# A change to a kernel

A Trainium2 kernel in raw Bass. Each change is traced through the code before it is run; then its result is given, and at the end why.

## The inputs

From the reference program:

~~~python
kernel_name = 'mk_conv_seq_d2_conv_nchw64_4b49e2'
~~~

The reference program's inputs, by name, type and shape:

~~~text
x: float32 [8, 64, 128, 128]
L0_conv_Wq: float32 [64, 64]
L0_conv_bq: float32 [64]
L0_conv_Wk: float32 [64, 64]
L0_conv_bk: float32 [64]
L0_conv_dw0: float32 [64, 1, 5, 1]
L0_conv_bdw0: float32 [64]
L0_conv_pw0: float32 [64, 64]
L0_conv_bpw0: float32 [64]
L0_conv_g0: float32 [64]
L0_conv_be0: float32 [64]
L0_conv_dw1: float32 [64, 1, 1, 5]
L0_conv_bdw1: float32 [64]
L0_conv_pw1: float32 [64, 64]
L0_conv_bpw1: float32 [64]
L0_conv_g1: float32 [64]
L0_conv_be1: float32 [64]
L0_conv_Wh: float32 [64, 128]
L0_conv_bh: float32 [64]
L0_conv_Wo: float32 [64, 64]
L0_conv_bo: float32 [64]
L0_conv_Wp: float32 [64, 64]
L0_conv_bp: float32 [64]
L0_conv_gn: float32 [64]
L0_conv_bn_: float32 [64]
L1_conv_in_proj_w: float32 [256, 64]
L1_conv_conv_w: float32 [128, 4]
L1_conv_conv_b: float32 [128]
L1_conv_x_proj_w: float32 [36, 128]
L1_conv_dt_proj_w: float32 [128, 4]
L1_conv_dt_proj_b: float32 [128]
L1_conv_A_log: float32 [128, 16]
L1_conv_D: float32 [128]
L1_conv_out_proj_w: float32 [64, 128]
L1_conv_proj_w: float32 [64, 64]
L1_conv_proj_b: float32 [64]
L1_conv_ln_g: float32 [64]
L1_conv_ln_b: float32 [64]
~~~

## The kernel

This version passes the check below. Parts that the changes do not touch are left out, as marked.

~~~python
from contextlib import ExitStack
import numpy as np
import concourse.bass as bass
from concourse import mybir
F32 = mybir.dt.float32
BF16 = mybir.dt.bfloat16
ALU = mybir.AluOpType
ACT = mybir.ActivationFunctionType
AX = mybir.AxisListType
LN_EXP = "natural_log_exp_and_others"
P = 128
B, C, H, W = 8, 64, 128, 128
HP, WP = H // 2, W // 2
N = HP * WP
TB = 512
NQ = N // TB
KT = N // P
MAX_ROW_T = 20
PADH = HP + 4
D = 128
S = 16
TAPS = 4
EPS = 1e-5
INV_STD = float(1.0 / np.sqrt(1.0 + 1e-5))
TILES = B * H * W // TB
TPI = TILES // B
PAIRS = TPI // 2
HEAD = 64
TAIL = 576
LAYOUT = [
# ... lines 31 to 44 left out
NCOL = _o
def operand(tile, name):
    o, r, c = AT[name]
    return tile[0:r, o:o + c]
def attention_phase(nc, x, small, sel, zn):
    with ExitStack() as ctx:
        def sb(name, shape, dt=F32):
            return ctx.enter_context(nc.sbuf_tensor(name, shape, dt))
        def psum(name):
            return ctx.enter_context(nc.psum_tensor(name, [P, TB], F32))
        def sem(name):
            return ctx.enter_context(nc.semaphore(name))
# ... lines 57 to 61 left out
        xb = sb("xb", [P, PADH * WP])
        xv = xb[0:64, :].rearrange("p (h w) -> p h w", w=WP)
        xh = xb[64:128, :].rearrange("p (h w) -> p h w", w=WP + 4)
        yc = sb("yc", [P, N])
        yg = sb("yg", [P, N])
        tg = sb("tg", [P, N])
        kf = sb("kf", [P, N])
        qf = sb("qf", [P, N])
        ka = sb("ka", [P, N], BF16)
        qh = sb("qh", [P, N], BF16)
        qm = sb("qm", [P, N], BF16)
        v = sb("v", [P, KT, C + 1])
        sg = sb("sg", [P, TB])
        kb = sb("kb", [P, TB])
        prob = [sb(f"prob{i}", [P, TB]) for i in range(3)]
        mpart = sb("mpart", [P, 32])
        mq = sb("mq", [P, 4])
        osb = sb("osb", [P, TB])
# ... lines 80 to 88 left out
        gsum = sb("gsum", [P, 1])
        gapf = sb("gapf", [P, 1])
        dwq = sb("dwq", [P, 5])
        woq = sb("woq", [64, 64])
# ... lines 93 to 95 left out
        wc = sb("wc", [P, P])
        bqq = sb("bqq", [P, 2])
        st = [psum(f"st{i}") for i in range(2)]
        s1 = [psum(f"s1{i}") for i in range(2)]
# ... lines 100 to 102 left out
        vb = psum("vb")
        zt = zb[:, 0:4 * (C + 1)].rearrange("p (q c) -> p q c", c=C + 1)
# ... lines 105 to 108 left out
        pool_passed = sem("a_pool_passed")
        zeroed = sem("zeroed")
        x_in = [sem(f"x_in{i}") for i in range(2)]
        rows_added = sem("rows_added")
        pooled = [sem(f"pooled{i}") for i in range(2)]
        conv_step = sem("conv_step")
        conv_done = sem("conv_done")
        setup_v = sem("setup_v")
        setup_p = sem("setup_p")
        setup_a = sem("setup_a")
        gap_v = sem("gap_v")
        tg_ready = sem("tg_ready")
        q_mm = sem("q_mm")
        k_mm = sem("k_mm")
        sig_done = sem("sig_done")
        kb_done = sem("kb_done")
        kf_done = sem("kf_done")
        kh_done = sem("kh_done")
        ka_done = sem("ka_done")
        v_mm = sem("v_mm")
        v_done = sem("v_done")
        gelu_done = sem("gelu_done")
        ph_mm = sem("ph_mm")
        qf_done = sem("qf_done")
        qh_done = sem("qh_done")
        qm_done = sem("qm_done")
        krow = sem("krow")
# ... lines 136 to 143 left out
        o_done = sem("o_done")
        zt_mm = sem("zt_mm")
        z_step = sem("z_step")
        var_done = sem("var_done")
        ln_step = sem("ln_step")
# ... lines 149 to 153 left out
        def _(sp):
            sp.dma_start(wt[:, :], small).then_inc(small_in, 16)
            sp.wait_ge(zeroed, 3)
            sp.dma_start(zn[0:HEAD, :], zeros[0:HEAD, :]).then_inc(pads_out, 16)
            for i in range(TAIL // 64):
                o = HEAD + B * N + 64 * i
                sp.dma_start(zn[o:o + 64, :], zeros[0:64, :]).then_inc(pads_out, 16)
            def load_x(b, first):
                with sp.Fori(0, 4) as c2:
                    for s in range(2):
                        sp.wait_ge(pooled[s], (b * 4 + c2) * 2)
                        for h in range(2):
                            sp.dma_start(xin[s][64 * h:64 * h + 64, :, :].rearrange("p h w -> p (h w)"),
                                         x[b, :, bass.ds((c2 * 2 + s) * 2048, 2048)]).then_inc(x_in[s], 16)
            def store_zn(b):
                with sp.Fori(0, NQ // 2) as j2:
                    for s in range(2):
                        sp.wait_ge(zn_ready[s], b * (NQ // 2) + j2 + 1)
                        dst = zn[bass.ds(HEAD + b * N + (j2 * 2 + s) * TB, TB), :]
                        sp.dma_start(dst.rearrange("(q p) c -> p q c", p=P),
                                     znb[s][:, :, :]).then_inc(zn_out[s], 16)
            load_x(0, True)
            with sp.Fori(0, B - 1) as b:
                load_x(b + 1, False)
                store_zn(b)
            store_zn(B - 1)
            for s in range(2):
                sp.wait_ge(zn_out[s], 16 * B * NQ // 2)
            sp.wait_ge(pads_out, 16 * (1 + TAIL // 64))
        @block.gpsimd
        def _(pool):
            pool.memset(zeros[:, :], 0.0).then_inc(zeroed, 1)
            pool.memset(xb[:, :], 0.0).then_inc(zeroed, 1)
            pool.memset(v[:, :, C:C + 1], 1.0).then_inc(zeroed, 1)
            pool.wait_ge(zeroed, 3)
            with pool.Fori(0, B) as b:
                pool.wait_ge(v_mm, b * 4)
                pool.wait_ge(tg_ready, b * 2)
                pool.wait_ge(conv_done, b * 2)
                pool.sem_inc(pool_passed, 1)
                with pool.Fori(0, 4) as c2:
                    for s in range(2):
                        c = c2 * 2 + s
                        pool.wait_ge(x_in[s], (b * 4 + c2 + 1) * 32)
                        pool.wait_ge(pooled[1 - s], (b * 4 + c2 + s) * 2)
                        pool.tensor_tensor(rowsum[:, :, :], xin[s][:, 0:16:2, :], xin[s][:, 1:16:2, :],
                                           ALU.add).then_inc(rows_added, 1)
                        pool.wait_ge(rows_added, (b * 4 + c2) * 2 + s + 1)
                        pool.tensor_tensor(xv[:, bass.ds(2 + c * 8, 8), :], rowsum[0:64, :, 0:W:2],
                                           rowsum[0:64, :, 1:W:2], ALU.add).then_inc(pooled[s], 1)
                        pool.tensor_tensor(xh[:, bass.ds(c * 8, 8), 2:2 + WP], rowsum[64:128, :, 0:W:2],
                                           rowsum[64:128, :, 1:W:2], ALU.add).then_inc(pooled[s], 1)
        @block.vector
        def _(dve):
            dve.wait_ge(small_in, 16)
            dve.tensor_scalar(dwq[:, :], w("dw"), 0.25, None, ALU.mult).then_inc(setup_v, 1)
            dve.tensor_scalar(woq[:, :], w("woT"), 0.25, None, ALU.mult).then_inc(setup_v, 1)
            for i in range(2):
                dve.tensor_scalar(sbr[:, i:i + 1], w(f"g{i}"), INV_STD, None, ALU.mult).then_inc(setup_v, 1)
            dve.wait_ge(setup_v, 4)
            for i in range(2):
                dve.tensor_scalar(pws[:, i, :], w(f"pw{i}"), sbr[:, i:i + 1], None, ALU.mult).then_inc(setup_v, 1)
            for i in range(2):
                dve.scalar_tensor_tensor(tbr[:, i, 0:1], w(f"bpw{i}"), sbr[:, i:i + 1], w(f"be{i}"),
                                         ALU.mult, ALU.add).then_inc(setup_v, 1)
            dve.wait_ge(setup_p, 2)
            dve.tensor_scalar(wc[:, :], st[0][:, 0:P], C ** -0.5, None, ALU.mult).then_inc(setup_v, 1)
            dve.tensor_scalar(bqq[:, 0:1], st[1][:, 0:1], w("bh"), C ** -0.5, ALU.add, ALU.mult).then_inc(setup_v, 1)
            def convolutions(b):
                yv = yc[0:64, :].rearrange("p (h w) -> p h w", w=WP)
                yh = yc[64:128, :].rearrange("p (h w) -> p h w", w=WP)
                for k in range(5):
                    iv = xv[:, k:k + HP, :]
                    ih = xh[:, :, k:k + WP]
                    if k == 0:
                        dve.wait_ge(gelu_done, b * NQ)
                        dve.tensor_scalar(yv, iv, dwq[0:64, k:k + 1], None, ALU.mult).then_inc(conv_step, 1)
                        dve.tensor_scalar(yh, ih, dwq[64:128, k:k + 1], None, ALU.mult).then_inc(conv_step, 1)
                    else:
                        done = conv_done if k == 4 else conv_step
                        dve.wait_ge(conv_step, b * 8 + 2 * k)
                        dve.scalar_tensor_tensor(yv, iv, dwq[0:64, k:k + 1], yv, ALU.mult,
                                                 ALU.add).then_inc(done, 1)
                        dve.scalar_tensor_tensor(yh, ih, dwq[64:128, k:k + 1], yh, ALU.mult,
                                                 ALU.add).then_inc(done, 1)
            def maxima(g):
                for t in range(32):
                    dve.wait_ge(s1_mm, g * 32 + t + 1)
                    dve.tensor_reduce(mpart[:, t:t + 1], s1[t % 2][:, :], AX.X, ALU.max).then_inc(s1_max, 1)
                    if t % 8 == 7:
                        qb = t // 8
                        dve.wait_ge(s1_max, g * 32 + t + 1)
                        if t == 7:
                            dve.wait_ge(mrow_mm, g)
                        dve.tensor_reduce(mq[:, qb:qb + 1], mpart[:, t - 7:t + 1], AX.X,
                                          ALU.max).then_inc(mq_done, 1)
            def normalise(b, j2, s):
                g = b * NQ + j2 * 2 + s
                dve.wait_ge(zt_mm, g + 1)
                dve.reciprocal(rden[:, :], zt[:, :, C]).then_inc(z_step, 1)
                dve.wait_ge(z_step, g * 9 + 1)
                for qb in range(4):
                    vq = v[:, bass.ds((j2 * 2 + s) * 4 + qb, 1), 0:C].rearrange("p a c -> p (a c)")
                    dve.scalar_tensor_tensor(z[:, qb, :], zt[:, qb, 0:C], rden[:, qb:qb + 1], vq,
                                             ALU.mult, ALU.add).then_inc(z_step, 1)
                for qb in range(4):
                    dve.wait_ge(z_step, g * 9 + 2 + qb)
                    dve.bn_stats(stats[:, qb, :], z[:, qb, :]).then_inc(z_step, 1)
                dve.wait_ge(z_step, g * 9 + 9)
                dve.sem_inc(dve_passed, 1)
                for qb in range(4):
                    dve.bn_aggr(mv[:, qb, :], stats[:, qb, :]).then_inc(var_done, 1)
                dve.wait_ge(rstd_done, g + 1)
                dve.wait_ge(var_done, g * 4 + 4)
                for qb in range(4):
                    dve.tensor_scalar(zn1[:, qb, :], z[:, qb, :], mv[:, qb, 0:1], rstd[:, qb:qb + 1],
                                      ALU.subtract, ALU.mult).then_inc(ln_step, 1)
                dve.wait_ge(ln_step, g * 5 + 4)
                dve.tensor_tensor(zn2[:, :, :], zn1[:, :, :], w("gn").unsqueeze(1).broadcast_to([P, 4, C]),
                                  ALU.mult).then_inc(ln_step, 1)
                dve.wait_ge(ln_step, g * 5 + 5)
                dve.wait_ge(zn_out[s], (b * (NQ // 2) + j2) * 16)
                dve.tensor_tensor(znb[s][:, :, :], zn2[:, :, :], w("bn").unsqueeze(1).broadcast_to([P, 4, C]),
                                  ALU.add).then_inc(zn_ready[s], 1)
            with dve.Fori(0, B) as b:
                for s in range(2):
                    dve.wait_ge(pooled[s], (b + 1) * 8)
                dve.tensor_reduce(gsum[0:64, :], xv[:, 2:2 + HP, :], AX.XY, ALU.add).then_inc(gap_v, 1)
                dve.tensor_reduce(gsum[64:128, :], xh[:, :, 2:2 + WP], AX.XY, ALU.add).then_inc(gap_v, 1)
                dve.wait_ge(gap_v, b * 3 + 2)
                dve.tensor_scalar(gapf[:, :], gsum[:, :], 1.0 / (16 * N), None, ALU.mult).then_inc(gap_v, 1)
                convolutions(b)
                with dve.Fori(0, NQ) as ch:
                    g = b * NQ + ch
                    cols = bass.ds(ch * TB, TB)
                    dve.wait_ge(sig_done, g + 1)
                    dve.wait_ge(k_mm, g + 1)
                    dve.scalar_tensor_tensor(kb[:, :], st[1][:, :], w("bk"), sg[:, :], ALU.add,
                                             ALU.mult).then_inc(kb_done, 1)
                    dve.wait_ge(kb_done, g + 1)
                    dve.tensor_tensor(kf[:, cols], kb[:, :], tg[:, cols], ALU.add).then_inc(kf_done, 1)
                    dve.wait_ge(kh_done, g + 1)
                    dve.tensor_tensor(ka[64:128, cols], kf[64:128, cols], ka[64:128, cols],
                                      ALU.subtract).then_inc(ka_done, 1)
                dve.wait_ge(ka_done, (b + 1) * NQ)
                dve.memset(kf[64:65, :], 1.0).then_inc(krow, 1)
                with dve.Fori(0, 4) as c:
                    dve.wait_ge(v_mm, b * 4 + c + 1)
                    dve.tensor_tensor(v[:, bass.ds(c * 8, 8), 0:C], vb[:, :].rearrange("p (t c) -> p t c", c=C),
                                      w("bo").unsqueeze(1).broadcast_to([P, 8, C]), ALU.add).then_inc(v_done, 1)
                with dve.Fori(0, NQ) as ch:
                    g = b * NQ + ch
                    cols = bass.ds(ch * TB, TB)
                    dve.wait_ge(qh_done, g + 1)
                    dve.tensor_tensor(qm[:, cols], qf[:, cols], qh[:, cols], ALU.subtract).then_inc(qm_done, 1)
                maxima(b * NQ)
                with dve.Fori(0, NQ // 2 - 1) as j2:
                    for s in range(2):
                        maxima(b * NQ + j2 * 2 + s + 1)
                        normalise(b, j2, s)
                maxima(b * NQ + NQ - 1)
                normalise(b, NQ // 2 - 1, 0)
                normalise(b, NQ // 2 - 1, 1)
        @block.scalar
        def _(act):
            def exps(g, next_cols):
                for t in range(KT):
                    if t == MAX_ROW_T and next_cols is not None:
                        max_row(g + 1, next_cols)
                    act.wait_ge(st_mm, g * KT + t + 1)
                    if t >= 3:
                        act.wait_ge(pv_mm, g * KT + t - 2)
                    act.activation(prob[t % 3][:, :], st[t % 2][:, :], ACT.Exp).then_inc(exp_done, 1)
            def max_row(g, cols):
                act.wait_ge(mrow_mm, g + 1)
                act.mul(qf[64:65, cols], rb[0:1, :], -1.0).then_inc(mrow_done, 1)
            def outputs(g):
                act.wait_ge(pv_mm, (g + 1) * KT)
                act.copy(osb[0:C + 1, :], ob[0:C + 1, :]).then_inc(o_done, 1)
            def rstds(g):
                act.wait_ge(var_done, g * 4 + 4)
                act.activation(lnv[:, :], mv[:, :, 1], ACT.Ln, bias=w("eps")).then_inc(setup_a, 1)
                act.wait_ge(setup_a, g + 1)
                act.activation(rstd[:, :], lnv[:, :], ACT.Exp, scale=-0.5).then_inc(rstd_done, 1)
            act.wait_ge(small_in, 16)
            with act.Fori(0, B) as b:
                act.wait_ge(gap_v, b * 3 + 3)
                tv = tg[0:64, :].rearrange("p (h w) -> p h w", w=WP)
                th = tg[64:128, :].rearrange("p (h w) -> p h w", w=WP)
                act.wait_ge(kf_done, b * NQ)
                act.activation(tv, xv[:, 2:2 + HP, :], ACT.Copy, scale=gapf[0:64, :]).then_inc(tg_ready, 1)
                act.activation(th, xh[:, :, 2:2 + WP], ACT.Copy, scale=gapf[64:128, :]).then_inc(tg_ready, 1)
                with act.Fori(0, NQ) as ch:
                    g = b * NQ + ch
                    cols = bass.ds(ch * TB, TB)
                    act.wait_ge(q_mm, g + 1)
                    act.wait_ge(kb_done, g)
                    act.activation(sg[:, :], st[0][:, :], ACT.Sigmoid, bias=w("bq")).then_inc(sig_done, 1)
                    act.wait_ge(kf_done, g + 1)
                    act.copy(ka[:, cols], kf[:, cols]).then_inc(kh_done, 1)
                act.wait_ge(conv_done, b * 2 + 2)
                act.wait_ge(ph_mm, b * NQ)
                with act.Fori(0, NQ) as ch:
                    cols = bass.ds(ch * TB, TB)
                    act.activation(yg[:, cols], yc[:, cols], ACT.Gelu, bias=w("bdw")).then_inc(gelu_done, 1)
                act.wait_ge(setup_v, 10)
                with act.Fori(0, NQ) as ch:
                    g = b * NQ + ch
                    cols = bass.ds(ch * TB, TB)
                    act.wait_ge(ph_mm, g + 1)
                    act.activation(qf[:, cols], s1[0][:, :], ACT.Identity, bias=bqq[:, 0:1]).then_inc(qf_done, 1)
                    act.wait_ge(qf_done, g + 1)
                    act.copy(qh[:, cols], qf[:, cols]).then_inc(qh_done, 1)
                act.preload_act_table_set(LN_EXP)
                act.wait_ge(qm_done, (b + 1) * NQ)
                max_row(b * NQ, slice(0, TB))
                with act.Fori(0, NQ - 1) as j:
                    g = b * NQ + j
                    exps(g, bass.ds((j + 1) * TB, TB))
                    outputs(g)
                    rstds(g)
                g = b * NQ + NQ - 1
                exps(g, None)
                outputs(g)
                rstds(g)
        @block.tensor
        def _(pe):
            pe.wait_ge(small_in, 16)
            pe.wait_ge(setup_v, 8)
            for i in range(2):
                mm = pe.matmul(st[0][64 * i:64 * i + 64, 0:P], pws[:, i, :], w(f"whT{i}"), start=True, stop=True)
            mm.then_inc(setup_p, 1)
            for i in range(2):
                mm = pe.matmul(st[1][:, 0:1], w(f"whT{i}"), tbr[:, i, 0:1], start=(i == 0), stop=(i == 1))
            mm.then_inc(setup_p, 1)
            pe.wait_ge(setup_v, 10)
            def score_block(t, j):
                qb, kc = t // 8, t % 8
                q = bass.ds(j * TB + qb * P, P)
                keys = ka[:, kc * TB:kc * TB + TB]
                pe.matmul(s1[t % 2][:, :], qh[:, q], keys, start=True, stop=False)
                pe.matmul(s1[t % 2][:, :], qm[:, q], keys, start=False, stop=True).then_inc(s1_mm, 1)
            def maxima_blocks(g, j, t):
                pe.wait_ge(s1_max, g * 32 + t - 1) if t >= 2 else pe.wait_ge(s1_max, g * 32)
                score_block(t, j)
            def max_rows(g):
                pe.wait_ge(mq_done, g * 4 + 4)
                pe.wait_ge(mrow_done, g)
                for qb in range(4):
                    mm = pe.matmul(rb[0:1, qb * P:qb * P + P], mq[:, qb:qb + 1], w("ident"),
                                   start=True, stop=True)
                mm.then_inc(mrow_mm, 1)
            def chunk(g, j, ahead):
                pe.wait_ge(mrow_done, g + 1)
                q = qf[0:C + 1, bass.ds(j * TB, TB)]
                for t in range(KT + 2):
                    if t < KT:
                        if t >= 2:
                            pe.wait_ge(exp_done, g * KT + t - 1)
                        pe.matmul(st[t % 2][:, :], kf[0:C + 1, t * P:t * P + P], q,
                                  start=True, stop=True).then_inc(st_mm, 1)
                    if ahead and t < KT // 2:
                        for u in (2 * t, 2 * t + 1):
                            maxima_blocks(g + 1, j + 1, u)
                    if ahead and t == MAX_ROW_T - 2:
                        max_rows(g + 1)
                    if t >= 2:
                        k = t - 2
                        if k == 0:
                            pe.wait_ge(o_done, g)
                        pe.wait_ge(exp_done, g * KT + k + 1)
                        pe.matmul(ob[0:C + 1, :], v[:, k, :], prob[k % 3][:, :], start=(k == 0),
                                  stop=(k == KT - 1)).then_inc(pv_mm, 1)
                pe.wait_ge(o_done, g + 1)
                pe.wait_ge(ln_step, g * 5)
                for qb in range(4):
                    mm = pe.matmul(zt[:, qb, :], osb[0:C + 1, qb * P:qb * P + P], w("wpX"), start=True, stop=True)
                mm.then_inc(zt_mm, 1)
            with pe.Fori(0, B) as b:
                pe.wait_ge(tg_ready, b * 2 + 2)
                pe.sem_inc(pe_passed, 1)
                with pe.Fori(0, NQ) as ch:
                    g = b * NQ + ch
                    cols = bass.ds(ch * TB, TB)
                    pe.wait_ge(sig_done, g)
                    pe.sem_inc(pe_passed, 1)
                    pe.matmul(st[0][:, :], w("wqT"), tg[0:64, cols], start=True, stop=True).then_inc(q_mm, 1)
                    pe.wait_ge(kb_done, g)
                    pe.sem_inc(pe_passed, 1)
                    pe.matmul(st[1][:, :], w("wkT"), tg[0:64, cols], start=True, stop=True).then_inc(k_mm, 1)
                pe.wait_ge(zt_mm, b * NQ)
                for c in range(4):
                    pe.wait_ge(v_done, b * 4 + c)
                    for t in range(8):
                        kt = c * 8 + t
                        mm = pe.matmul(vb[:, t * C:t * C + C], xb[0:64, 2 * WP + kt * P:2 * WP + kt * P + P],
                                       woq[:, :], start=True, stop=True)
                    mm.then_inc(v_mm, 1)
                with pe.Fori(0, NQ) as ch:
                    g = b * NQ + ch
                    pe.wait_ge(gelu_done, g + 1)
                    pe.wait_ge(qf_done, g)
                    pe.matmul(s1[0][:, :], wc[:, :], yg[:, bass.ds(ch * TB, TB)], start=True,
                              stop=True).then_inc(ph_mm, 1)
                pe.wait_ge(qm_done, (b + 1) * NQ)
                pe.wait_ge(krow, b + 1)
                pe.wait_ge(v_done, b * 4 + 4)
                for t in range(32):
                    maxima_blocks(b * NQ, 0, t)
                max_rows(b * NQ)
                with pe.Fori(0, NQ - 1) as j:
                    chunk(b * NQ + j, j, True)
                chunk(b * NQ + NQ - 1, NQ - 1, False)
K = 14
LEAD = 4
LAG = 2
def mamba_phase(nc, zn, small, sel, out):
    with ExitStack() as ctx:
        def sb(name, shape, dt=F32):
            return ctx.enter_context(nc.sbuf_tensor(name, shape, dt))
        def psum(name):
            return ctx.enter_context(nc.psum_tensor(name, [P, TB], F32))
        def sem(name):
            return ctx.enter_context(nc.semaphore(name))
# ... lines 478 to 497 left out
        rest = sb("rest", [96, TB])
# ... lines 499 to 526 left out
        pool_passed = sem("m_pool_passed")
# ... lines 528 to 540 left out
        v_mm = sem("m_v_mm")
# ... lines 542 to 576 left out
        def _(sp):
            sp.dma_start(wt[:, :], small).then_inc(small_in, 16)
            sp.dma_start(selb[:, :, :].rearrange("p n m -> p (n m)"), sel).then_inc(small_in, 16)
            def load(tau, par):
                for k in range(3):
                    sp.dma_start(zw[par][:, k, :], zn[bass.ds(HEAD + tau * P + 64 * (k - 1), P), :])\
                      .then_inc(zw_in[par], 16)
            sp.sem_inc(out_dma[1], 16)
            load(0, 0)
            load(1, 1)
            for tau in (2, 3):
                sp.wait_ge(zr_done, 2 * tau - 2)
                load(tau, tau % 2)
            with sp.Fori(0, B) as b:
                with sp.Fori(0, PAIRS) as i:
                    for s in range(2):
                        g = b * TPI + i * 2 + s
                        sp.wait_ge(zr_done, g * 2 + 6)
                        load(g + 4, s)
                        sp.wait_ge(add_done, g + 2)
                        sp.dma_start(out[b, :, bass.ds((i * 2 + s) * TB, TB)], ot[s][:, :])\
                          .then_inc(out_dma[s], 16)
            for s in range(2):
                sp.wait_ge(out_dma[s], 16 * (TILES // 2 + s))
            for s in range(2):
                sp.wait_ge(zw_in[s], 48 * (TILES // 2 + 2))
        @block.gpsimd
        def _(pool):
            def prep(n, tau, par, first):
                if n == 9:
                    pool.wait_ge(tv_done, tau + 1)
                    pool.wait_ge(dl_done, tau)
                    pool.tensor_tensor(cv[:, :], ev[:, :], tv[:, :], ALU.subtract).then_inc(cv_done, 1)
                    pool.wait_ge(cv_done, tau + 1)
                    pool.wait_ge(lv_done, tau + 1)
                    pool.tensor_tensor(l2[:, :], lv[:, :], cv[:, :], ALU.add).then_inc(l2_done, 1)
            def post(n, g, s, k):
                if n == 7:
                    residual(g, 1 - s, k)
            def residual(g, par, k):
                pool.wait_ge(so_done, g + 1)
                pool.wait_ge(ures_done, g)
                pool.wait_ge(out_dma[par], k * 16)
                pool.tensor_tensor(ot[par][:, :], so[:, :], ures[par][:, :], ALU.add).then_inc(add_done, 1)
            def step(n, g, first):
                c = g * S + n
                pool.wait_ge(scan_done, c + 1)
                pool.wait_ge(cc_done, c + 1)
                if not first or n >= 4:
                    pool.wait_ge(sum_mm, c - 3)
                pool.tensor_tensor(pr[:, n % 4, :], h[:, n, :], cc[:, n % 8, :], ALU.mult).then_inc(prod_done, 1)
            for n in range(K):
                prep(n, 0, 0, True)
            for n in range(K):
                step(n, 0, True)
                prep(n, 1, 1, True)
            with pool.Fori(0, B) as b:
                with pool.Fori(0, PAIRS) as i:
                    for s in range(2):
                        g = b * TPI + i * 2 + s
                        for n in range(K, S):
                            step(n, g, False)
                        for n in range(K):
                            step(n, g + 1, False)
                            post(n, g, s, b * PAIRS + i)
                            prep(n, g + 2, s, False)
            residual(TILES, 1, TILES // 2)
        @block.vector
        def _(dve):
# ... lines 646 to 648 left out
            dve.wait_ge(small_in, 32)
            dve.tensor_tensor(tapw[:, 0, :], w("inT")[:, 0:P], w("tapA"), ALU.mult).then_inc(ini_v, 1)
            dve.tensor_tensor(tapw[:, 1, :], w("inT")[:, 0:P], w("tapB"), ALU.mult).then_inc(ini_v, 1)
            dve.wait_ge(ini_a, 1)
            dve.tensor_scalar(a[:, :], aexp[:, :], -1.0, None, ALU.mult).then_inc(ini_v, 1)
            dve.wait_ge(ini_p, 3)
            dve.tensor_copy(wdl[:, :], bbank[0][:, 0:P]).then_inc(ini_v, 1)
# ... lines 656 to 659 left out
            def row_weights(tau, par, k, m):
                dve.wait_ge(zw_in[par], (k + 1) * 48)
                dve.wait_ge(u_mm, tau)
                for r in range(2):
                    dve.tensor_tensor(zr[:, 2 * r:2 * r + 2, :, :],
                                      zw[par][:, r:r + 2, :].unsqueeze(2).broadcast_to([P, 2, 2, C]),
                                      rowW[:, m, 2 * r:2 * r + 2].unsqueeze(2).unsqueeze(3)
                                      .broadcast_to([P, 2, 2, C]), ALU.mult).then_inc(zr_done, 1)
            def prep(n, tau, par, k, m, first):
                if n == 1:
# ... lines 670 to 679 left out
                if n == 8:
# ... lines 681 to 684 left out
                    dve.wait_ge(cv_done, tau)
                    dve.tensor_scalar(tv[:, :], ev[:, :], 1.0, -1.0, ALU.add, ALU.add).then_inc(tv_done, 1)
                if n == 10:
                    dve.wait_ge(mid_done, tau + 1)
                    dve.tensor_tensor(bcs[par][32:64, :], rest[32:64, :], bcs[par][32:64, :], ALU.subtract)\
                       .then_inc(bcs_done, 1)
                if n == 11:
                    dve.wait_ge(rv_done, tau + 1)
                    dve.wait_ge(l2_done, tau + 1)
                    if not first:
                        dve.wait_ge(da_done, (tau - 1) * S)
                    dve.tensor_tensor(dl[par][:, :], l2[:, :], rv[:, :], ALU.add).then_inc(dl_done, 1)
                    dve.wait_ge(dl_done, tau + 1)
                    dve.wait_ge(xc_done, tau + 1)
                    dve.tensor_tensor(du[par][:, :], dl[par][:, :], xc[par][:, :], ALU.mult).then_inc(du_done, 1)
                if n == 13:
                    row_weights(tau + 1, 1 - par, k + par, m + 1)
            def post(n, g, s):
# ... lines 703 to 706 left out
                if n == 2:
                    dve.wait_ge(sum_mm, (g + 1) * S)
                    dve.scalar_tensor_tensor(ya[:, :], xc[s][:, :], w("Dv"), ybank[:, :], ALU.mult,
                                             ALU.add).then_inc(ya_done, 1)
                    dve.wait_ge(ya_done, g + 1)
                    dve.wait_ge(pc_mm, g)
                    dve.tensor_tensor(yb[:, :], ya[:, :], sz[s][:, :], ALU.mult).then_inc(yb_done, 1)
                if n == 12:
                    dve.wait_ge(rs_done, g + 1)
                    dve.wait_ge(so_done, g + 1)
                    dve.scalar_tensor_tensor(qn[:, :], pbank[0:64, :], pbc[:, :], rs[:, :], ALU.add,
                                             ALU.mult).then_inc(qn_done, 1)
            def inputs(n, g, par, first):
                if not first or n >= 4:
                    dve.wait_ge(scan_done, g * S + n - 3)
                dve.wait_ge(bb_mm, g * S + n + 1)
                if n == 0:
                    dve.wait_ge(du_done, g + 1)
                dve.tensor_tensor(db[:, n % 4, :], bbank[n % 2][:, :], du[par][:, :], ALU.mult)\
                   .then_inc(db_done, 1)
            def step(n, g, par, first, fresh):
# ... lines 728 to 736 left out
                dve.tensor_tensor_scan(h[:, n, :], da[:, n % 8, :], db[:, n % 4, :], h[:, n, TB - 1:TB],
                                       ALU.mult, ALU.add).then_inc(scan_done, 1)
            row_weights(0, 0, 0, 0)
            for n in range(K):
# ... lines 741 to 756 left out
        def _(act):
# ... lines 758 to 761 left out
            def prep(n, tau, par, first):
                if n == 2:
# ... lines 764 to 766 left out
                    if not first:
                        act.wait_ge(hist_done, tau * 2)
                    act.copy(u2[par][0:64, 2:2 + TB], ubank[0:64, :]).then_inc(u2_done, 1)
                    act.copy(u2[par][64:128, 3:3 + TB], ubank[64:128, :]).then_inc(u2_done, 1)
                if n == 4:
                    act.wait_ge(conv_mm, tau + 1)
                    if not first:
                        act.wait_ge(ya_done, tau - 1)
                    act.activation(xc[par][:, :], vbank[:, :], ACT.Silu, bias=w("convb")).then_inc(xc_done, 1)
                    act.wait_ge(z_mm, tau + 1)
                    if not first:
# ... lines 778 to 782 left out
                if n == 7:
                    act.wait_ge(v_mm, tau + 1)
                    act.activation(av[:, :], vbank[:, :], ACT.Abs, bias=w("dtb")).then_inc(abs_done, 1)
                    act.wait_ge(bc_mm, tau + 1)
# ... lines 787 to 799 left out
            def finish(g):
                act.wait_ge(qn_done, g)
                act.wait_ge(add_done, g)
                act.activation(so[:, :], qn[:, :], ACT.Silu, bias=w("lnb"), scale=w("lng")).then_inc(so_done, 1)
# ... lines 804 to 815 left out
            def decay(n, g, par, first):
                c = g * S + n
                if n == 0:
                    act.wait_ge(dl_done, g + 1)
                if not first or n >= 8:
                    act.wait_ge(scan_done, c - 7)
                act.activation(da[:, n % 8, :], dl[par][:, :], ACT.Exp, scale=a[:, n:n + 1]).then_inc(da_done, 1)
            def copy_c(n, g, first):
                c = g * S + n
                act.wait_ge(cc_mm, c + 1)
                if not first or n >= 8:
                    act.wait_ge(prod_done, c - 7)
                act.copy(cc[:, n % 8, :], cbank[n % 2][:, :]).then_inc(cc_done, 1)
            def step(n, g, par, first):
                if n + LEAD < S:
                    copy_c(n + LEAD, g, first)
                    decay(n + LEAD, g, par, first)
                else:
                    copy_c(n + LEAD - S, g + 1, False)
                    decay(n + LEAD - S, g + 1, 1 - par, False)
# ... lines 836 to 895 left out
            def spread_b(n, g, par, first):
                if not first or n >= 2:
                    pe.wait_ge(db_done, g * S + n - 1)
                pe.matmul(bbank[n % 2][:, :], selb[:, n, :], bcs[par][:, :], start=True, stop=True)\
                  .then_inc(bb_mm, 1)
            def spread_c(n, g, par, first):
                if n == 0:
                    pe.wait_ge(bcs_done, g + 1)
                    pe.wait_ge(mid_done, g + 1)
                if not first or n >= 2:
                    pe.wait_ge(cc_done, g * S + n - 1)
                pe.matmul(cbank[n % 2][:, :], selb[:, S + n, :], bcs[par][:, :], start=True, stop=True)\
                  .then_inc(cc_mm, 1)
            def add_state(n, g):
                pe.wait_ge(prod_done, g * S + n + 1)
                if n == 0:
                    pe.wait_ge(ya_done, g)
                pe.matmul(ybank[:, :], w("ident"), pr[:, n % 4, :], start=(n == 0), stop=(n == S - 1))\
                  .then_inc(sum_mm, 1)
# ... lines 915 to 946 left out
def program(nc, x, small, sel, out):
    zn = nc.dram_tensor("zn_tokens", (HEAD + B * N + TAIL, C), F32, kind="Internal").ap()
    attention_phase(nc, x, small, sel, zn)
    mamba_phase(nc, zn, small, sel, out)
# ... lines 951 to 977 left out
def kernel(**inputs):
# ... lines 979 to 992 left out
    tap = l1("conv_w")
# ... lines 994 to 1016 left out
    args = [nc.dram_tensor(n, v.shape, mybir.dt.from_np(v.dtype), kind="ExternalInput").ap()
            for n, v in arrays.items()]
    out = nc.dram_tensor("out", (B, C, H * W), F32, kind="ExternalOutput").ap()
# ... lines 1020 to 1023 left out
~~~

## The check

Each version is built for the chip and then run in the instruction-level simulator with its race detector on. The run must end, and the outputs must be finite and agree with the reference within bounds. A version can fail by a data race, a semaphore race, a deadlock, NaN or inf, wrong values, a read of memory that it has not written, or a refusal by the build. The simulator fills memory that was never written with NaN and refuses most reads of bytes that still belong to an earlier tile.

## Change 1, to the kernel above

~~~diff
--- before.py
+++ after.py
@@ -71,7 +71,7 @@
         qh = sb("qh", [P, N], BF16)
         qm = sb("qm", [P, N], BF16)
         v = sb("v", [P, KT, C + 1])
-        sg = sb("sg", [P, TB])
+        sg = [sb(f"sg{i}", [P, TB]) for i in range(2)]
         kb = sb("kb", [P, TB])
         prob = [sb(f"prob{i}", [P, TB]) for i in range(3)]
         mpart = sb("mpart", [P, 32])
@@ -111,8 +111,8 @@
         x_in = [sem(f"x_in{i}") for i in range(2)]
         rows_added = sem("rows_added")
         pooled = [sem(f"pooled{i}") for i in range(2)]
-        conv_step = sem("conv_step")
-        conv_done = sem("conv_done")
+        tap_v = sem("tap_v")
+        tap_h = sem("tap_h")
         setup_v = sem("setup_v")
         setup_p = sem("setup_p")
         setup_a = sem("setup_a")
@@ -121,7 +121,7 @@
         q_mm = sem("q_mm")
         k_mm = sem("k_mm")
         sig_done = sem("sig_done")
-        kb_done = sem("kb_done")
+        kb_done = [sem(f"kb_done{i}") for i in range(2)]
         kf_done = sem("kf_done")
         kh_done = sem("kh_done")
         ka_done = sem("ka_done")
@@ -129,7 +129,7 @@
         v_done = sem("v_done")
         gelu_done = sem("gelu_done")
         ph_mm = sem("ph_mm")
-        qf_done = sem("qf_done")
+        qf_done = [sem(f"qf_done{i}") for i in range(2)]
         qh_done = sem("qh_done")
         qm_done = sem("qm_done")
         krow = sem("krow")
@@ -187,9 +187,9 @@
             pool.memset(v[:, :, C:C + 1], 1.0).then_inc(zeroed, 1)
             pool.wait_ge(zeroed, 3)
             with pool.Fori(0, B) as b:
-                pool.wait_ge(v_mm, b * 4)
+                pool.wait_ge(v_mm, b * NQ)
                 pool.wait_ge(tg_ready, b * 2)
-                pool.wait_ge(conv_done, b * 2)
+                pool.wait_ge(tap_v, b * NQ * 5)
                 pool.sem_inc(pool_passed, 1)
                 with pool.Fori(0, 4) as c2:
                     for s in range(2):
@@ -203,6 +203,20 @@
                                            rowsum[0:64, :, 1:W:2], ALU.add).then_inc(pooled[s], 1)
                         pool.tensor_tensor(xh[:, bass.ds(c * 8, 8), 2:2 + WP], rowsum[64:128, :, 0:W:2],
                                            rowsum[64:128, :, 1:W:2], ALU.add).then_inc(pooled[s], 1)
+                yh = yc[64:128, :].rearrange("p (h w) -> p h w", w=WP)
+                pool.wait_ge(pooled[0], (b + 1) * 8)
+                pool.wait_ge(pooled[1], (b + 1) * 8)
+                pool.wait_ge(gelu_done, b * NQ)
+                pool.wait_ge(setup_v, 4)
+                pool.sem_inc(pool_passed, 1)
+                for k in range(5):
+                    if k == 0:
+                        pool.tensor_scalar(yh, xh[:, :, 0:WP], dwq[64:128, 0:1], None, ALU.mult).then_inc(tap_h, 1)
+                    else:
+                        pool.wait_ge(tap_h, b * 5 + k)
+                        pool.sem_inc(pool_passed, 1)
+                        pool.scalar_tensor_tensor(yh, xh[:, :, k:k + WP], dwq[64:128, k:k + 1], yh, ALU.mult,
+                                                  ALU.add).then_inc(tap_h, 1)
         @block.vector
         def _(dve):
             dve.wait_ge(small_in, 16)
@@ -219,23 +233,17 @@
             dve.wait_ge(setup_p, 2)
             dve.tensor_scalar(wc[:, :], st[0][:, 0:P], C ** -0.5, None, ALU.mult).then_inc(setup_v, 1)
             dve.tensor_scalar(bqq[:, 0:1], st[1][:, 0:1], w("bh"), C ** -0.5, ALU.add, ALU.mult).then_inc(setup_v, 1)
-            def convolutions(b):
-                yv = yc[0:64, :].rearrange("p (h w) -> p h w", w=WP)
-                yh = yc[64:128, :].rearrange("p (h w) -> p h w", w=WP)
+            def vertical(b, ch):
+                yv = yc[0:64, bass.ds(ch * TB, TB)].rearrange("p (h w) -> p h w", w=WP)
                 for k in range(5):
-                    iv = xv[:, k:k + HP, :]
-                    ih = xh[:, :, k:k + WP]
+                    rows = xv[:, bass.ds(ch * 8 + k, 8), :]
                     if k == 0:
                         dve.wait_ge(gelu_done, b * NQ)
-                        dve.tensor_scalar(yv, iv, dwq[0:64, k:k + 1], None, ALU.mult).then_inc(conv_step, 1)
-                        dve.tensor_scalar(yh, ih, dwq[64:128, k:k + 1], None, ALU.mult).then_inc(conv_step, 1)
+                        dve.tensor_scalar(yv, rows, dwq[0:64, 0:1], None, ALU.mult).then_inc(tap_v, 1)
                     else:
-                        done = conv_done if k == 4 else conv_step
-                        dve.wait_ge(conv_step, b * 8 + 2 * k)
-                        dve.scalar_tensor_tensor(yv, iv, dwq[0:64, k:k + 1], yv, ALU.mult,
-                                                 ALU.add).then_inc(done, 1)
-                        dve.scalar_tensor_tensor(yh, ih, dwq[64:128, k:k + 1], yh, ALU.mult,
-                                                 ALU.add).then_inc(done, 1)
+                        dve.wait_ge(tap_v, (b * NQ + ch) * 5 + k)
+                        dve.scalar_tensor_tensor(yv, rows, dwq[0:64, k:k + 1], yv, ALU.mult,
+                                                 ALU.add).then_inc(tap_v, 1)
             def maxima(g):
                 for t in range(32):
                     dve.wait_ge(s1_mm, g * 32 + t + 1)
@@ -279,47 +287,52 @@
                 for s in range(2):
                     dve.wait_ge(pooled[s], (b + 1) * 8)
                 dve.tensor_reduce(gsum[0:64, :], xv[:, 2:2 + HP, :], AX.XY, ALU.add).then_inc(gap_v, 1)
-                dve.tensor_reduce(gsum[64:128, :], xh[:, :, 2:2 + WP], AX.XY, ALU.add).then_inc(gap_v, 1)
-                dve.wait_ge(gap_v, b * 3 + 2)
-                dve.tensor_scalar(gapf[:, :], gsum[:, :], 1.0 / (16 * N), None, ALU.mult).then_inc(gap_v, 1)
-                convolutions(b)
-                with dve.Fori(0, NQ) as ch:
-                    g = b * NQ + ch
-                    cols = bass.ds(ch * TB, TB)
-                    dve.wait_ge(sig_done, g + 1)
-                    dve.wait_ge(k_mm, g + 1)
-                    dve.scalar_tensor_tensor(kb[:, :], st[1][:, :], w("bk"), sg[:, :], ALU.add,
-                                             ALU.mult).then_inc(kb_done, 1)
-                    dve.wait_ge(kb_done, g + 1)
-                    dve.tensor_tensor(kf[:, cols], kb[:, :], tg[:, cols], ALU.add).then_inc(kf_done, 1)
-                    dve.wait_ge(kh_done, g + 1)
-                    dve.tensor_tensor(ka[64:128, cols], kf[64:128, cols], ka[64:128, cols],
-                                      ALU.subtract).then_inc(ka_done, 1)
+                dve.wait_ge(gap_v, b * 3 + 1)
+                for half in range(2):
+                    dve.tensor_scalar(gapf[64 * half:64 * half + 64, :], gsum[0:64, :], 1.0 / (16 * N), None,
+                                      ALU.mult).then_inc(gap_v, 1)
+                with dve.Fori(0, NQ // 2) as c2:
+                    for s in range(2):
+                        ch = c2 * 2 + s
+                        g = b * NQ + ch
+                        cols = bass.ds(ch * TB, TB)
+                        vertical(b, ch)
+                        dve.wait_ge(sig_done, g + 1)
+                        dve.wait_ge(k_mm, g + 1)
+                        dve.scalar_tensor_tensor(kb[:, :], s1[s][:, :], w("bk"), sg[s][:, :], ALU.add,
+                                                 ALU.mult).then_inc(kb_done[s], 1)
+                        dve.wait_ge(kb_done[s], b * (NQ // 2) + c2 + 1)
+                        dve.tensor_tensor(kf[:, cols], kb[:, :], tg[:, cols], ALU.add).then_inc(kf_done, 1)
+                        dve.wait_ge(v_mm, g + 1)
+                        dve.tensor_tensor(v[:, bass.ds(ch * 4, 4), 0:C],
+                                          vb[:, 0:4 * C].rearrange("p (t c) -> p t c", c=C),
+                                          w("bo").unsqueeze(1).broadcast_to([P, 4, C]), ALU.add).then_inc(v_done, 1)
+                        dve.wait_ge(kh_done, g + 1)
+                        dve.tensor_tensor(ka[64:128, cols], kf[64:128, cols], ka[64:128, cols],
+                                          ALU.subtract).then_inc(ka_done, 1)
                 dve.wait_ge(ka_done, (b + 1) * NQ)
                 dve.memset(kf[64:65, :], 1.0).then_inc(krow, 1)
-                with dve.Fori(0, 4) as c:
-                    dve.wait_ge(v_mm, b * 4 + c + 1)
-                    dve.tensor_tensor(v[:, bass.ds(c * 8, 8), 0:C], vb[:, :].rearrange("p (t c) -> p t c", c=C),
-                                      w("bo").unsqueeze(1).broadcast_to([P, 8, C]), ALU.add).then_inc(v_done, 1)
                 with dve.Fori(0, NQ) as ch:
                     g = b * NQ + ch
                     cols = bass.ds(ch * TB, TB)
                     dve.wait_ge(qh_done, g + 1)
                     dve.tensor_tensor(qm[:, cols], qf[:, cols], qh[:, cols], ALU.subtract).then_inc(qm_done, 1)
                 maxima(b * NQ)
+                maxima(b * NQ + 1)
                 with dve.Fori(0, NQ // 2 - 1) as j2:
                     for s in range(2):
-                        maxima(b * NQ + j2 * 2 + s + 1)
+                        maxima(b * NQ + j2 * 2 + s + 2)
                         normalise(b, j2, s)
-                maxima(b * NQ + NQ - 1)
                 normalise(b, NQ // 2 - 1, 0)
                 normalise(b, NQ // 2 - 1, 1)
         @block.scalar
         def _(act):
-            def exps(g, next_cols):
+            def exps(g, next_cols, rest):
                 for t in range(KT):
                     if t == MAX_ROW_T and next_cols is not None:
                         max_row(g + 1, next_cols)
+                    if t == KT - 6 and rest:
+                        rstds(g - 1)
                     act.wait_ge(st_mm, g * KT + t + 1)
                     if t >= 3:
                         act.wait_ge(pv_mm, g * KT + t - 2)
@@ -329,6 +342,7 @@
                 act.mul(qf[64:65, cols], rb[0:1, :], -1.0).then_inc(mrow_done, 1)
             def outputs(g):
                 act.wait_ge(pv_mm, (g + 1) * KT)
+                act.wait_ge(zt_mm, g)
                 act.copy(osb[0:C + 1, :], ob[0:C + 1, :]).then_inc(o_done, 1)
             def rstds(g):
                 act.wait_ge(var_done, g * 4 + 4)
@@ -343,37 +357,43 @@
                 act.wait_ge(kf_done, b * NQ)
                 act.activation(tv, xv[:, 2:2 + HP, :], ACT.Copy, scale=gapf[0:64, :]).then_inc(tg_ready, 1)
                 act.activation(th, xh[:, :, 2:2 + WP], ACT.Copy, scale=gapf[64:128, :]).then_inc(tg_ready, 1)
-                with act.Fori(0, NQ) as ch:
-                    g = b * NQ + ch
-                    cols = bass.ds(ch * TB, TB)
-                    act.wait_ge(q_mm, g + 1)
-                    act.wait_ge(kb_done, g)
-                    act.activation(sg[:, :], st[0][:, :], ACT.Sigmoid, bias=w("bq")).then_inc(sig_done, 1)
-                    act.wait_ge(kf_done, g + 1)
-                    act.copy(ka[:, cols], kf[:, cols]).then_inc(kh_done, 1)
-                act.wait_ge(conv_done, b * 2 + 2)
+                with act.Fori(0, NQ // 2) as c2:
+                    for s in range(2):
+                        ch = c2 * 2 + s
+                        g = b * NQ + ch
+                        cols = bass.ds(ch * TB, TB)
+                        act.wait_ge(q_mm, g + 1)
+                        act.wait_ge(kb_done[s], b * (NQ // 2) + c2)
+                        act.activation(sg[s][:, :], st[s][:, :], ACT.Sigmoid, bias=w("bq")).then_inc(sig_done, 1)
+                        act.wait_ge(kf_done, g + 1)
+                        act.copy(ka[:, cols], kf[:, cols]).then_inc(kh_done, 1)
+                act.wait_ge(tap_v, (b + 1) * NQ * 5)
+                act.wait_ge(tap_h, (b + 1) * 5)
                 act.wait_ge(ph_mm, b * NQ)
                 with act.Fori(0, NQ) as ch:
                     cols = bass.ds(ch * TB, TB)
                     act.activation(yg[:, cols], yc[:, cols], ACT.Gelu, bias=w("bdw")).then_inc(gelu_done, 1)
                 act.wait_ge(setup_v, 10)
-                with act.Fori(0, NQ) as ch:
-                    g = b * NQ + ch
-                    cols = bass.ds(ch * TB, TB)
-                    act.wait_ge(ph_mm, g + 1)
-                    act.activation(qf[:, cols], s1[0][:, :], ACT.Identity, bias=bqq[:, 0:1]).then_inc(qf_done, 1)
-                    act.wait_ge(qf_done, g + 1)
-                    act.copy(qh[:, cols], qf[:, cols]).then_inc(qh_done, 1)
+                with act.Fori(0, NQ // 2) as c2:
+                    for s in range(2):
+                        g = b * NQ + c2 * 2 + s
+                        cols = bass.ds((c2 * 2 + s) * TB, TB)
+                        act.wait_ge(ph_mm, g + 1)
+                        act.activation(qf[:, cols], s1[s][:, :], ACT.Identity, bias=bqq[:, 0:1])\
+                           .then_inc(qf_done[s], 1)
+                        act.wait_ge(qf_done[s], b * (NQ // 2) + c2 + 1)
+                        act.copy(qh[:, cols], qf[:, cols]).then_inc(qh_done, 1)
                 act.preload_act_table_set(LN_EXP)
                 act.wait_ge(qm_done, (b + 1) * NQ)
                 max_row(b * NQ, slice(0, TB))
-                with act.Fori(0, NQ - 1) as j:
+                exps(b * NQ, slice(TB, 2 * TB), False)
+                outputs(b * NQ)
+                with act.Fori(1, NQ - 1) as j:
                     g = b * NQ + j
-                    exps(g, bass.ds((j + 1) * TB, TB))
+                    exps(g, bass.ds((j + 1) * TB, TB), True)
                     outputs(g)
-                    rstds(g)
                 g = b * NQ + NQ - 1
-                exps(g, None)
+                exps(g, None, True)
                 outputs(g)
                 rstds(g)
         @block.tensor
@@ -403,7 +423,13 @@
                     mm = pe.matmul(rb[0:1, qb * P:qb * P + P], mq[:, qb:qb + 1], w("ident"),
                                    start=True, stop=True)
                 mm.then_inc(mrow_mm, 1)
-            def chunk(g, j, ahead):
+            def project(g):
+                pe.wait_ge(o_done, g + 1)
+                pe.wait_ge(ln_step, g * 5)
+                for qb in range(4):
+                    mm = pe.matmul(zt[:, qb, :], osb[0:C + 1, qb * P:qb * P + P], w("wpX"), start=True, stop=True)
+                mm.then_inc(zt_mm, 1)
+            def chunk(g, j, ahead, behind):
                 pe.wait_ge(mrow_done, g + 1)
                 q = qf[0:C + 1, bass.ds(j * TB, TB)]
                 for t in range(KT + 2):
@@ -417,6 +443,8 @@
                             maxima_blocks(g + 1, j + 1, u)
                     if ahead and t == MAX_ROW_T - 2:
                         max_rows(g + 1)
+                    if behind and t == 3:
+                        project(g - 1)
                     if t >= 2:
                         k = t - 2
                         if k == 0:
@@ -424,46 +452,40 @@
                         pe.wait_ge(exp_done, g * KT + k + 1)
                         pe.matmul(ob[0:C + 1, :], v[:, k, :], prob[k % 3][:, :], start=(k == 0),
                                   stop=(k == KT - 1)).then_inc(pv_mm, 1)
-                pe.wait_ge(o_done, g + 1)
-                pe.wait_ge(ln_step, g * 5)
-                for qb in range(4):
-                    mm = pe.matmul(zt[:, qb, :], osb[0:C + 1, qb * P:qb * P + P], w("wpX"), start=True, stop=True)
-                mm.then_inc(zt_mm, 1)
             with pe.Fori(0, B) as b:
                 pe.wait_ge(tg_ready, b * 2 + 2)
                 pe.sem_inc(pe_passed, 1)
-                with pe.Fori(0, NQ) as ch:
+                for ch in range(NQ):
                     g = b * NQ + ch
-                    cols = bass.ds(ch * TB, TB)
-                    pe.wait_ge(sig_done, g)
+                    cols = slice(ch * TB, ch * TB + TB)
+                    pe.wait_ge(kb_done[ch % 2], b * (NQ // 2) + ch // 2)
                     pe.sem_inc(pe_passed, 1)
-                    pe.matmul(st[0][:, :], w("wqT"), tg[0:64, cols], start=True, stop=True).then_inc(q_mm, 1)
-                    pe.wait_ge(kb_done, g)
+                    pe.matmul(st[ch % 2][:, :], w("wqT"), tg[0:64, cols], start=True, stop=True).then_inc(q_mm, 1)
+                    pe.matmul(s1[ch % 2][:, :], w("wkT"), tg[0:64, cols], start=True, stop=True).then_inc(k_mm, 1)
+                    pe.wait_ge(v_done, g)
                     pe.sem_inc(pe_passed, 1)
-                    pe.matmul(st[1][:, :], w("wkT"), tg[0:64, cols], start=True, stop=True).then_inc(k_mm, 1)
-                pe.wait_ge(zt_mm, b * NQ)
-                for c in range(4):
-                    pe.wait_ge(v_done, b * 4 + c)
-                    for t in range(8):
-                        kt = c * 8 + t
-                        mm = pe.matmul(vb[:, t * C:t * C + C], xb[0:64, 2 * WP + kt * P:2 * WP + kt * P + P],
-                                       woq[:, :], start=True, stop=True)
+                    for t in range(4):
+                        o = 2 * WP + (ch * 4 + t) * P
+                        mm = pe.matmul(vb[:, t * C:t * C + C], xb[0:64, o:o + P], woq[:, :], start=True, stop=True)
                     mm.then_inc(v_mm, 1)
-                with pe.Fori(0, NQ) as ch:
-                    g = b * NQ + ch
-                    pe.wait_ge(gelu_done, g + 1)
-                    pe.wait_ge(qf_done, g)
-                    pe.matmul(s1[0][:, :], wc[:, :], yg[:, bass.ds(ch * TB, TB)], start=True,
-                              stop=True).then_inc(ph_mm, 1)
+                with pe.Fori(0, NQ // 2) as c2:
+                    for s in range(2):
+                        ch = c2 * 2 + s
+                        pe.wait_ge(gelu_done, b * NQ + ch + 1)
+                        pe.wait_ge(qf_done[s], b * (NQ // 2) + c2)
+                        pe.matmul(s1[s][:, :], wc[:, :], yg[:, bass.ds(ch * TB, TB)], start=True,
+                                  stop=True).then_inc(ph_mm, 1)
                 pe.wait_ge(qm_done, (b + 1) * NQ)
                 pe.wait_ge(krow, b + 1)
-                pe.wait_ge(v_done, b * 4 + 4)
+                pe.wait_ge(v_done, (b + 1) * NQ)
                 for t in range(32):
                     maxima_blocks(b * NQ, 0, t)
                 max_rows(b * NQ)
-                with pe.Fori(0, NQ - 1) as j:
-                    chunk(b * NQ + j, j, True)
-                chunk(b * NQ + NQ - 1, NQ - 1, False)
+                chunk(b * NQ, 0, True, False)
+                with pe.Fori(1, NQ - 1) as j:
+                    chunk(b * NQ + j, j, True, True)
+                chunk(b * NQ + NQ - 1, NQ - 1, False, True)
+                project(b * NQ + NQ - 1)
 K = 14
 LEAD = 4
 LAG = 2
~~~

### Trace

**Step 1. The hunks.** N = 4096, NQ = 8, KT = 32.
- `sg` becomes two buffers (2 KiB more per partition).
- `conv_step`/`conv_done` become `tap_v`/`tap_h`; `kb_done` and `qf_done` become pairs.
- Pool: waits `v_mm` b*8, `tap_v` b*40; five horizontal taps move to it.
- DVE: `vertical(b, ch)` per chunk; `gapf` is made from `gsum[0:64]`; k is read from `s1[s]`; the `v` add moves into the chunk loop, four tiles each; `maxima` runs one chunk further ahead of `normalise`.
- ACT: sigmoid from `st[s]`, `qf` from `s1[s]`; `rstds(g - 1)` sits at t = 26 of `exps(g)`; `outputs` waits `zt_mm` g.
- PE: q into `st[ch % 2]`, k into `s1[ch % 2]`, v per chunk; ph alternates `s1`; `project(g - 1)` runs at t = 3 of chunk g.

**Step 2. Global average.** `gsum[64:128]` is no longer written. Who reads it? Both `tensor_scalar` calls read `gsum[0:64, :]`, after `wait_ge(gap_v, b * 3 + 1)`. Both halves of `xin` hold the same image, so the sum is unchanged. Output partitions 64-127 from input 0-63: the VectorE page tracks input and output start quadrants separately and only holds such an instruction. Increments are 1 + 2 = 3 per image, matching ACT's `b * 3 + 3`. `gapf` of the next image is written after `pooled` of that image, which follows Pool's `tg_ready` b*2 wait, so ACT has read it.

**Step 3. Vertical taps.** Rows ch*8+k for 8 rows: ch 0 reads 0-7 to 4-11; ch 7, k 4 reads 60-67 of 68. The output is 8×64 = 512 columns. For b = 1, ch = 3, k = 2 the wait is (8+3)*5+2 = 57; 55 earlier increments plus taps 0 and 1 give 57. ACT waits (b+1)*40 and `tap_h` (b+1)*5 before Gelu. Overwriting `yc` waits `gelu_done` b*8 on both engines.

**Step 4. Horizontal taps on Pool.** Operands are SBUF only. `dwq` is the first `setup_v` increment; Pool waits 4. Each tap waits for its predecessor, b*5+k. Does anything order the last tap's read of `xh` before the next image's write? No `tap_h` wait stands at the top of the loop, and `v_mm`, `tg_ready`, `tap_v` do not imply it. Between them stand `rowsum`'s `tensor_tensor` and `wait_ge(rows_added, ...)`, whose increment belongs to a Pool instruction issued after the tap. Both accesses use partitions 64-127, so each Q7 core touches only its own; the GPSIMD page has a core start N+1 only after finishing its share of N, and an instruction complete only once all eight cores are done. The later `rows_added` therefore covers the tap's reads.
Legality: `scalar_tensor_tensor` with a pointer scalar on Pool is new here. The Trainium skill does not say whether Pool takes it; no printed rule refuses it. This remains a risk.

**Step 5. q and k banks.** ch 0 and 1 use both pairs with waits b*4. ch 2 waits `kb_done[0]` b*4+1: kb of ch 0 followed `sig_done`, so `st[0]` and `s1[0]` have both been read. ch 7 waits `kb_done[1]` b*4+3, kb of ch 5. At an image start, `st` was released by the `exp_done` wait at k = 31 of the last chunk, and `s1` by `mq_done` in the last `max_rows`. For b = 0 `st` held setup results; `setup_v` 10 closes that. `sg[s]` is rewritten after `kb_done[s]` b*4+c2, correct per parity.

**Step 6. v.** PE waits `v_done` g before writing `vb`; DVE waits `v_mm` g+1. First trip 0/1, b = 1 ch 3: 11/12, last 63/64. Columns 0-255 hold four 64-column tiles, reads `[:, 0:4 * C]`. The PE's removed `zt_mm` wait covered its own matmuls only. Can DVE overwrite `v` while a prior image's PV reads it? `v_mm` belongs to a later matmul, and matmuls complete in program order. DVE's own reads in `normalise` are covered by its `z_step` waits. PE reads `xb` after `tg_ready`; Pool overwrites it after v_mm b*8.
Cycle? PE ch 1 v needs DVE's ch 0 v add, which needs PE's ch 0 q, k and v and ACT's ch 0 sigmoid. ACT's `ka` copy needs kf, issued before the v add. None found.

**Step 7. ph and qf.** First ph writes of `s1[0]`, `s1[1]` overwrite k values of ch 6 and 7: `gelu_done` b*8+1 follows ACT's `kf_done` wait for ch 7, hence kb. Later ones wait `qf_done[s]` b*4+c2. Maxima blocks reuse `s1` after `qm_done`, which follows every qf.

**Step 8. Delayed projection.** DVE order: maxima 0, 1, then 2, N0, 3, N1, ... 7, N5, N6, N7: eight of each. PE chunk 1 emits maxima 2 and project(0) at t = 3. Project(0) waits `o_done` 1, from outputs(0), which needs pv_mm 32 (chunk 0) and `zt_mm` 0. Chunk 3: project(2) waits `ln_step` 10, N0 and N1; N1 follows maxima 3, emitted in chunk 2, and needs rstds(1), at t = 26 of exps(2), itself fed by st matmuls of chunk 2. PE's maxima 4 blocks in chunk 3 need DVE past N1, with the same sources. ACT at t = 26 of exps(2) waits var of N1, needing maxima 3 (issued by t = 15) and project(1) (t = 3). It runs.
Last: project(6) at t = 3 of chunk 7, rstds(6) at t = 26, then outputs(7), project(7) waiting `ln_step` 35 (N6), rstds(7), N7. It runs too; for b = 1 each count adds 8 chunks.

**Step 9. Single buffers there.** `osb`: outputs(g) waits `zt_mm` g, project(g-1) finished. `zt`: project(g) waits `ln_step` g*5, after every zt read of g-1. `ob`: k = 0 waits `o_done` g. `mq`: at t = 7, `mrow_mm` ≥ g; maxima 2 needs max_rows(1), which is chunk 0, t = 18. `mv`: next `bn_aggr` follows `rstd_done`. The `ob`, `rb`, `zb` declarations are left out; their names and the bank count allow separate banks.

**Step 10. Cross-engine deadlock with SP.** load_x(b+1) needs Pool's image b+1, which now needs its taps of b, which need Gelu of b-1, already reachable. None needs a zn store of b.

**Step 11. Space.** Growth is 2 KiB; `wt` width is left out, so no total is formed. Two more semaphores are small beside the 256 on the core, of which some are reserved.

**Step 12. Weighing.** No unordered access, miscount or cycle was found. The riskiest new access is `osb` and `zt` around the late projection, closed by `act.wait_ge(zt_mm, g)` and `pe.wait_ge(ln_step, g * 5)`. What remains is Pool's `scalar_tensor_tensor` at the build, and the `xh` reuse in Step 4. The forecast is a pass.

Verdict before the run: it passes the check (chance of passing: 77 in 100).

### Result

The version was refused by the build.

~~~text
ValueError: I-324: Engine Pool is invalid for TensorScalarPtr instruction. Must be DVE. A scalar_tensor_tensor runs only on the Vector engine (DVE), and the compiler refuses the program. Use nc.vector.scalar_tensor_tensor
  line 1042, in kernel: program(nc, *args, out)
  line 971, in program: attention_phase(nc, x, small, sel, zn)
  line 183, in attention_phase: @block.gpsimd
  line 218, in _: pool.scalar_tensor_tensor(yh, xh[:, :, k:k + WP], dwq[64:128, k:k + 1], yh, ALU.mult,
~~~

## Trying a fix

I-324 refuses `pool.scalar_tensor_tensor(yh, ...)`, taps 1 to 4 of the horizontal convolution: Pool may not run it. Step 4 named this as a risk but did not settle it. The change set it off by moving the taps from `dve` to `pool`; every other printed `scalar_tensor_tensor` is on `dve`. The k = 0 `pool.tensor_scalar` was accepted before line 218. The repair must form each later tap from a product and an add, with space for the product. `yg[64:128, :]` is free once `ph_mm` reaches b * 8 and until Gelu, which waits for `tap_h`. A new 16 KiB buffer or a return to `dve` would also serve, but this needs neither. Increments become 1 + 4 * 2 = 9 per image.

~~~diff
--- before.py
+++ after.py
@@ -207,5 +207,7 @@
                 pool.wait_ge(pooled[0], (b + 1) * 8)
                 pool.wait_ge(pooled[1], (b + 1) * 8)
+                part = yg[64:128, :].rearrange("p (h w) -> p h w", w=WP)
                 pool.wait_ge(gelu_done, b * NQ)
+                pool.wait_ge(ph_mm, b * NQ)
                 pool.wait_ge(setup_v, 4)
                 pool.sem_inc(pool_passed, 1)
@@ -214,8 +216,11 @@
                         pool.tensor_scalar(yh, xh[:, :, 0:WP], dwq[64:128, 0:1], None, ALU.mult).then_inc(tap_h, 1)
                     else:
-                        pool.wait_ge(tap_h, b * 5 + k)
+                        pool.wait_ge(tap_h, b * 9 + 2 * k - 1)
                         pool.sem_inc(pool_passed, 1)
-                        pool.scalar_tensor_tensor(yh, xh[:, :, k:k + WP], dwq[64:128, k:k + 1], yh, ALU.mult,
-                                                  ALU.add).then_inc(tap_h, 1)
+                        pool.tensor_scalar(part, xh[:, :, k:k + WP], dwq[64:128, k:k + 1], None,
+                                           ALU.mult).then_inc(tap_h, 1)
+                        pool.wait_ge(tap_h, b * 9 + 2 * k)
+                        pool.sem_inc(pool_passed, 1)
+                        pool.tensor_tensor(yh, part, yh, ALU.add).then_inc(tap_h, 1)
         @block.vector
         def _(dve):
@@ -369,5 +374,5 @@
                         act.copy(ka[:, cols], kf[:, cols]).then_inc(kh_done, 1)
                 act.wait_ge(tap_v, (b + 1) * NQ * 5)
-                act.wait_ge(tap_h, (b + 1) * 5)
+                act.wait_ge(tap_h, (b + 1) * 9)
                 act.wait_ge(ph_mm, b * NQ)
                 with act.Fori(0, NQ) as ch:
~~~

Only `tensor_scalar` and `tensor_tensor` stay on Pool, both accepted in earlier lines. Each product from k = 2 on waits for the previous add and that of k = 1 for the k = 0 product, each add waits for its product, and ACT waits for all nine. The last product's read of `xh` is now awaited before the final add, so the doubt of Step 4 closes too. The `ph_mm` wait brings no cycle, since the previous image's projections need nothing from Pool's current image. No SBUF is added. A fault hidden behind the build refusal remains the main risk. Chance of passing: 85 in 100.

The patched version failed with a data race.

~~~text
RaceCondition: Serialization hazard (Pool instruction with Q7 core 0 reading SBUF partitions 64-79 then Pool instruction with Q7 core 4 reading SBUF partitions 64-79): the earlier instruction is Pool instruction #45 and engine Pool is only synchronized with Pool instructions through #44 when the current instruction issues; two Q7 cores both reading, or both writing, the same 16 SBUF partitions at the same time can corrupt data and hang the Pool engine (seen on trn2 hardware). Make the Pool engine wait for the earlier instruction's completion before it issues the current one.
Earlier instruction:
I-360 :  PL TensorTensor out=[dt.float32@yc_set+262144:[[4096, 64], [1, 4096]]] in=[dt.float32@yg_set+262144:[[4096, 64], [1, 4096]], dt.float32@yc_set+262144:[[4096, 64], [1, 4096]]] op=AluOpType.add  update:S[tap_h]++1
Current instruction:
[cut]
~~~

### A second try, on top of the first

The build refusal is gone, so the first cause held; a race behind it now shows, and the first patch left it open. The message names the earlier instruction as I-360, the Pool add into `yc` that raises `tap_h`. It starts at partition 64, so core 0 serves partitions 64-79. The current one is cut; it puts core 4 on 64-79, so it starts at partition 0. That is likely the next image's `rowsum` add over all partitions. Its waits cover `pooled`, `tap_v`, `gelu_done` and others only later or for other work: Pool awaits add k before product k + 1, but no wait follows the ninth increment. Moving the taps to Pool brought this in. A Pool wait for `tap_h` (b + 1) * 9 after the taps closes it, and serves the last image too.

~~~diff
--- before.py
+++ after.py
@@ -223,4 +223,6 @@
                         pool.sem_inc(pool_passed, 1)
                         pool.tensor_tensor(yh, part, yh, ALU.add).then_inc(tap_h, 1)
+                pool.wait_ge(tap_h, (b + 1) * 9)
+                pool.sem_inc(pool_passed, 1)
         @block.vector
         def _(dve):
~~~

After the wait, Pool has seen all nine increments, so the final add is complete before any instruction that starts at partition 0. Within an image, the `rows_added` and `pooled` waits already separate the full-width `rowsum` adds from the half-width ones, and all nine tap operations start at partition 64. The count needs only Pool's own work, so no cycle arises. What remains is a further fault, later in the run, that this race hid. Chance of passing: 85 in 100.

The patched version passed the check.

The run of the second patch confirms that one Pool wait for all nine `tap_h` increments closes the race; the patched version was not run on a chip. Both patches cure their faults and leave the taps on Pool. They add order: the taps now wait for the previous image's `ph_mm`, and Pool's work on the next image waits for the taps to complete. The first forecast's "Only `tensor_scalar` and `tensor_tensor` stay on Pool" is false: three `memset` calls do too.

## Why change 1 failed

The engine rule comes from the build's message, and the runs bear it out: a `scalar_tensor_tensor` belongs to the Vector engine. Before the change the fused tap stood in `convolutions` as `dve.scalar_tensor_tensor(yh, ih, ...)`, so the engine protected it.

The run of the first patch showed a second rule. A Pool instruction must be complete before another one issues if different Q7 cores in the two both read, or both write, the same 16 partitions. Cores are counted from the start partition of the operand, and program order does not synchronise them. Change 1 already broke this rule: its last tap also starts at partition 64, and the next image's `rowsum` add, over all 128 partitions, starts at 0. No wait in that version covers the last tap before that add. On DVE the taps involved no Q7 cores. The refusal hid this, since that version was never simulated.

On a chip. The build refuses this version, so no program exists and nothing reaches a chip.

The trace in hindsight. Step 4 went wrong twice. It found the right call and wrote "no printed rule refuses it", then left it as a remaining risk while the forecast stayed a pass. An unsettled point was taken as permission. The code did hold a hint: every fused multiply-add with a tensor stood in the `dve` block, while Pool's compute calls were `memset` and `tensor_tensor`. A new instruction kind on Pool was therefore unproven, and it is reached at `k` = 1 whatever the schedule.

Step 4 also argued for the reuse of `xh` with "each Q7 core touches only its own". That is true only of operands with the same start partition, since cores are counted from the operand's start partition. For `xh` the conclusion holds: the tap reads it and the next image's add writes it from partition 64, and `rows_added` comes only after all eight cores have finished the `rowsum` add and so the earlier taps. But the `rowsum` add itself has nothing before it that waits for the last tap, and it gives partitions 64-79 to core 4 where the tap gave them to core 0. Step 4 looked for a shared buffer and missed the shared partitions, so "No unordered access" in Step 12 was wrong. The patched version adds that wait after the taps. The recounted waits, 57 in Step 3 and 35 in Step 8, are right.

To carry over. When a change moves work from the Vector engine to Pool, check each instruction kind for that engine before its waits: `scalar_tensor_tensor` is refused on Pool, while the patched version's `tensor_scalar` multiply and `tensor_tensor` add are accepted. Then compare start partitions: where two Pool instructions have different cores both read, or both write, the same 16 partitions, make Pool wait for the earlier one before it issues the later, across loop trips too, even where they share no buffer.
